# A change to a kernel

A Trainium2 kernel in raw Bass. Each change is traced through the code before it is run; then its result is given, and at the end why.

## The inputs

From the reference program:

~~~python
kernel_name = 'mk_adaln_d1_jaxref_r4_a2eb44'
~~~

The reference program's inputs, by name, type and shape:

~~~text
L0_attn_x: float32 [8, 1024, 256]
L0_attn_wq: float32 [256, 256]
L0_attn_aq: float32 [16, 256]
L0_attn_bq: float32 [256, 16]
L0_attn_wk: float32 [256, 256]
L0_attn_ak: float32 [16, 256]
L0_attn_bk: float32 [256, 16]
L0_attn_wv: float32 [256, 256]
L0_attn_av: float32 [16, 256]
L0_attn_bv: float32 [256, 16]
L0_attn_wo: float32 [256, 256]
L0_attn_ao: float32 [16, 256]
L0_attn_bo: float32 [256, 16]
L0_ffn_Wg: float32 [4, 256]
L0_ffn_bg: float32 [4]
L0_ffn_Wi: float32 [1024, 256]
L0_ffn_Wo: float32 [256, 1024]
L0_ffn_A: float32 [4, 4, 256]
L0_ffn_B: float32 [4, 1024, 4]
L0_c: float32 [8, 256]
L0_wmod: float32 [256, 1536]
~~~

## The kernel

This version passes the check below. Parts that the changes do not touch are left out, as marked.

~~~python
from contextlib import ExitStack
import concourse.bass as bass
from concourse import mybir
F32 = mybir.dt.float32
BF16 = mybir.dt.bfloat16
I32 = mybir.dt.int32
ALU = mybir.AluOpType
ACT = mybir.ActivationFunctionType
AX = mybir.AxisListType
P = 128
DH = 16
HG = 4
SPLIT = 6
Q_PARTS = (0, 0, 1, 1, 0, 2)
K_PARTS = (0, 1, 0, 1, 2, 0)
KS = SPLIT * DH
BIG = -3.0e38
LN_EPS = 1e-5
RSQRT_SEED = float(0x5F3759DF)
GATE_MIN = 0.25
DENSE = frozenset("su t1 pj vp ct op t2 rt rx mt rb fa wa ce nm".split())
GOES_ON = {"fa": "fb", "wa": "w"}
def attention_units():
    return [(c, kt) for c in range(2) for kt in range(4 * (c + 1))]
UNITS = attention_units()
NU = len(UNITS)
GROUPS = 4
MAX_BANKS = 3
SCORE_BANKS = 2
NM_UNIT = NU - 3
HALF_READ = (7, NU - 1)
VG_UNIT = 8
V_FREE = (GROUPS - 2) * NU + VG_UNIT + 1
V_NEEDED = (GROUPS - 1) * NU + VG_UNIT
def max_steps():
    steps = []
    for qt in range(8):
        if qt >= 4:
            steps += [(h, 1, qt, 0) for h in range(HG)]
        heads = {0: [4], 1: [2, 2] if qt < 4 else [2, 1, 1]}.get(qt % 4, [1] * HG)
        steps += [(sum(heads[:i]), n, qt, qt // 4) for i, n in enumerate(heads)]
    assert len(steps) % MAX_BANKS == 0
    return steps
def unit_queries(c, kt):
    q0 = max(kt * P, c * 512)
    return q0, (c + 1) * 512 - q0
def score_steps(slot, c, kt):
    n = unit_queries(c, kt)[1]
    heads = {128: 4, 256: 2}.get(n, 1)
    return [("qk", slot, c, kt, h, heads) for h in range(0, HG, heads)]
def max_keys(qt, chunk):
    return min((qt + 1) * P - chunk * 512, 512)
def pe_cost(step):
    if step[0] == "mx":
        _, _, _, heads, qt, chunk = step
        return (max_keys(qt, chunk) + P * (qt // 4 == chunk)) * heads / 2.4
    return {"ct": 300, "op": 1750, "t1": 300, "t2": 300, "rt": 1000, "rx": 200, "mt": 500, "rb": 300,
            "pj": 1750, "vp": 1750, "fa": 1950, "fb": 250, "wa": 1750, "w": 1750, "ce": 450, "nm": 850}.get(step[0], 0)
def body_plan(pre, post, lead):
    queue = []
    def put(unit, *steps):
        queue.extend((unit, (s,)) for s in steps)
    early = [("pj", w, ot, half) for ot in range(2) for half in range(2) for w in "qk"]
    early.insert(4, ("ps", 0))
    late = [("vp", i) for i in range(4)]
    if post:
        put(1, ("ce", GROUPS - 1, 1))
    if pre:
        put(0, ("ls1",))
    if post:
        put(1, *[("ct", i) for i in range(4)])
    if pre:
        put(1, ("ln1",))
    if post:
        put(2, *[("op", i) for i in range(4)])
    if pre:
        put(3, *[("t1", i) for i in range(4)], ("xin",))
        put(4, *early[:5])
    if post:
        put(9, ("ls2",), ("ln2",))
# ... lines 81 to 94 left out
    elif pre:
        put(V_FREE, *late)
    unit_cost = [8 * 512 / 2.4 if kt < 4 * c else 8 * (512 - 128 * (kt % 4)) / 2.4 for c, kt in UNITS]
    row_maxima = [3, 4, 4, 4, 4, 5, 5, 5, 5, 0, 0, 0]
    parts_left = pre
    fixed = 8 * pe_cost(("ce",)) + 4 * pe_cost(("nm",))
    total = GROUPS * (sum(unit_cost) + sum(pe_cost(("mx", 0, *s)) for s in max_steps())) + fixed
    total += sum(pe_cost(s) for _, q in queue for s in q)
    spent = 0.0
# ... lines 104 to 106 left out
    for u in range(GROUPS * NU):
# ... lines 108 to 113 left out
        if k in (5, 1) and u > 1:
            pinned.append(("ce", g, 0) if k == 5 else ("ce", g - 1, 1))
        fillers = []
        first = sum(row_maxima[:k])
        mx = [("mx", (g + 1) % 2, *s) for s in max_steps()[first:first + row_maxima[k]]] if more else []
# ... lines 119 to 154 left out
def relus_covered(steps):
    steps = list(steps)
    for i in range(len(steps) - 1):
        if steps[i][0] == steps[i + 1][0] == "fb":
            near = [j for j in range(i + 2, len(steps)) if steps[j][0] in ("mx", "qk")]
            if near:
                steps.insert(i + 1, steps.pop(near[0]))
    return steps
def hidden_quads(half):
    return [(("fa", half, ft), ("fa", half, ft + 1), ("fb", half, ft), ("fb", half, ft + 1))
            for ft in range(0, 8, 2)]
# ... lines 166 to 173 left out
    mx = [("mx", 0, *s) for s in max_steps()]
# ... lines 175 to 177 left out
    plan += [("ms",), ("ps", 1), ("nm", 0)] + score_steps(0, *UNITS[0])
    return plan
def epilogue_plan():
    plan = [("xl",), ("ce", GROUPS - 1, 1)] + [("ct", i) for i in range(4)] + [("op", i) for i in range(4)]
    plan += [("ls2",), ("ln2",)] + [("t2", i) for i in range(4)] + [("rt",), ("rx",), ("ro",)]
    plan += [("mt", v) for v in range(2)] + [("rb", half) for half in range(2)]
    for half in range(2):
        for quad in hidden_quads(half):
            plan += quad
        plan += [s for t in range(4) for s in (("wa", half, t), ("w", half, t))]
    return plan
N_PROJECTION_SETUP = 9
N_SETUP = 19
# ... lines 191 to 222 left out
def walk(eng, batches, run, late=None):
    counts = {}
    bank_next = [0]
    def phase(plan, it):
        steps, bank_next[0] = with_banks(plan, bank_next[0])
        held_back = []
        for s, bank in steps:
            def done(name, now=dict(counts)):
                return now.get(name, 0)
            if held_back and s[0] not in ("mx", "pv", "qk"):
                run(*held_back.pop())
            if s[0] == late:
                held_back.append((s, done, it, bank))
            else:
                run(s, done, it, bank)
                if held_back and s[0] == "mx":
                    run(*held_back.pop())
            for n in tallied(s, bank):
                counts[n] = counts.get(n, 0) + 1
    phase(prologue_plan(), -1)
    phase(body_plan(pre=True, post=False, lead=True), 0)
    for it in range(1, batches - 1):
        phase(body_plan(pre=True, post=True, lead=True), it)
    phase(body_plan(pre=False, post=True, lead=False), batches - 1)
    phase(epilogue_plan(), batches)
def after(eng, sem, value):
    if value > 0:
        eng.wait_ge(sem, value)
def adaln_block(nc, x, wq, aq, bq, wk, ak, bk, wv, av, bv, wo, ao, bo, Wg, bg, Wi, Wo, A, Bm, c, wmod, out):
    NB, S, D = x.shape
    R = aq.shape[0]
    F = Wi.shape[0]
    E, RK, _ = A.shape
    T = S // P
    KC = D // P
    FT = F // P
    HB = S // 2
    LORA_SCALE = 1.0 / R
    SCORE_SCALE = float(DH) ** -0.5
    assert (S, D, R, F, E * RK, NB) == (1024, 256, DH, 1024, DH, 8)
    x_t = x.rearrange("b (t p) d -> b p t d", p=P)
    out_t = out.rearrange("b (t p) d -> b t p d", p=P)
    with ExitStack() as ctx:
        def sb(name, shape, dt=F32):
            return ctx.enter_context(nc.sbuf_tensor(name, shape, dt))
        def sem(name):
            return ctx.enter_context(nc.semaphore(name))
        ident = sb("ident", [P, P])
        ident_b = sb("ident_b", [P, P], BF16)
        causal_b = sb("causal_b", [P, P], BF16)
        w_t = sb("w_t", [P, 4, KC, D])
        wi_t = sb("wi_t", [P, KC, F])
        wo_t = sb("wo_t", [P, FT, D])
        rout_t = sb("rout_t", [P, KC, 32])
        b_stack = sb("b_stack", [P, F], BF16)
        bg_b = sb("bg_b", [P, E])
        prio = sb("prio", [P, T, E])
        mod_t = sb("mod_t", [P, NB, 8])
        mod1 = sb("mod1", [P, 4])
        mod2 = sb("mod2", [P, 4])
        gates_b = sb("gates_b", [P, 2 * D])
        xin = sb("xin", [P, T, D])
        x1 = sb("x1", [P, T, D])
        h_t = sb("h_t", [P, KC, S])
        ctx_n = sb("ctx_n", [P, T, D])
        c_t = sb("c_t", [P, KC, S])
        v_st = sb("v_st", [P, T, D])
        v_g = sb("v_g", [P, 2, T, HG, 32])
        q_part = sb("q_part", [P, 2, 3, S], BF16)
        k_part = sb("k_part", [P, 2, 3, S], BF16)
        rest = sb("rest", [P, 2, HB])
        q_st = sb("q_st", [P, 2, HG, S], BF16)
        k_st = sb("k_st", [P, 2, HG, S], BF16)
        probs = sb("probs", [P, 2, HG, HB])
        o_sb = sb("o_sb", [P, 2, HB])
        hid = sb("hid", [P, FT, HB])
        second = sb("second", [P, 2, HB])
        ob = sb("ob", [P, 2, D])
        ratio_b = sb("ratio_b", [P, 2, HB])
        low_st = sb("low_st", [P, 2, S], BF16)
        low_w = sb("low_w", [P, 2, T, SPLIT, DH], BF16)
        rout_sb = sb("rout_sb", [P, D])
        m_row = sb("m_row", [8, S], BF16)
        negm = sb("negm", [P, T, HG])
        negm_left = sb("negm_left", [P, T - 4, HG])
        m_w = sb("m_w", [P, T, HG, 2], BF16)
        rsum = sb("rsum", [P, 4, HG])
        stats = sb("stats", [P, T, 6])
        fence = sb("fence", [P, 4])
# ... lines 312 to 343 left out
        st = ctx.enter_context(nc.psum_tensor("st", [P, SCORE_BANKS, HB], F32))
        ov = ctx.enter_context(nc.psum_tensor("ov", [P, HB], F32))
        mxs = ctx.enter_context(nc.psum_tensor("mxs", [P, MAX_BANKS, HB], F32))
        dense = ctx.enter_context(nc.psum_tensor("dense", [P, 2, HB], F32))
        def dense_bank(bank):
            db = dense[:, bank or 0, :]
            return db, db.bitcast(BF16)
        of_group = [s[2:5] for u in UNITS for s in score_steps(0, *u)]
        assert len(of_group) % SCORE_BANKS == 0
        def score_bank(ch, kt, h0):
            return of_group.index((ch, kt, h0)) % SCORE_BANKS
        def evacuated(eng, done):
            for i in range(2):
                after(eng, dense_free[i], done(f"bank{i}"))
        q_d, k_d = (nc.dram_tensor(f"{w}_parts_scratch", [2, P, 3, S], BF16, kind="Internal").ap() for w in "qk")
        gates_d = nc.dram_tensor("gates_scratch", [NB, 2 * D], F32, kind="Internal").ap()
# ... lines 360 to 363 left out
        expert_in = sem("expert_in")
        zeroed = sem("zeroed")
        consts_ready = sem("consts_ready")
        ones_ready = sem("ones_ready")
        gates_out = sem("gates_out")
        setup_chain = sem("setup_chain")
        cond_exp = sem("cond_exp")
        xin_in = sem("xin_in")
        x1_in = sem("x1_in")
        gates_in = sem("gates_in")
        norm1_ready = sem("norm1_ready")
        norm2_ready = sem("norm2_ready")
        norm_chain = sem("norm_chain")
        dense_full = sem("dense_full")
        dense_free = [sem(f"dense_free{i}") for i in range(2)]
        base_full = sem("base_full")
        relu_done = sem("relu_done")
        part1_ready = sem("part1_ready")
        rest_ready = sem("rest_ready")
        part2_ready = sem("part2_ready")
        part3_ready = sem("part3_ready")
        stack_in = [[sem(f"stack_in{s}{half}") for half in range(2)] for s in range(2)]
        parts_out = [sem(f"parts_out{i}") for i in range(2)]
        max_full = sem("max_full")
        max_free = sem("max_free")
        negm_split = sem("negm_split")
        negm_ready = sem("negm_ready")
        negm_hi = sem("negm_hi")
        m_row_in = sem("m_row_in")
        scores_ready = sem("scores_ready")
        exp_done = sem("exp_done")
        fenced = sem("fenced")
        masked = sem("masked")
        vg_ready = sem("vg_ready")
        pv_done = sem("pv_done")
        ov_free = sem("ov_free")
        rsum_ready = sem("rsum_ready")
        x1_ready = sem("x1_ready")
        route_chain = sem("route_chain")
        route_diff = sem("route_diff")
        route_exp = sem("route_exp")
        route_ready = sem("route_ready")
        hid_ready = sem("hid_ready")
        out_scaled = sem("out_scaled")
        out_ready = sem("out_ready")
        out_done = [sem(f"out_done{i}") for i in range(2)]
        WNAMES = "qkvo"
        NORM_LINKS = 2 * T + 1 + 2 + 3 * 3
        ROUTE_LINKS = 23
        block = ctx.enter_context(nc.Block())
        @block.sync
        def _(sp):
            sp.dma_start(c_raw[0:NB, :], c).then_inc(cond_in, 16)
            sp.dma_start(wmod_sb, wmod.rearrange("(k p) n -> p k n", p=P)).then_inc(wmod_in, 16)
            sp.dma_start(xin[:, :, :], x_t[0]).then_inc(xin_in, 16)
            sp.wait_ge(zeroed, 2)
            for m, (w, a, b) in enumerate(((wq, aq, bq), (wk, ak, bk), (wv, av, bv), (wo, ao, bo))):
                sp.dma_start(w_raw[:, m], w.rearrange("(t p) d -> p t d", p=P)).then_inc(projections_in, 16)
# ... lines 422 to 431 left out
            def run(step, done, it, bank):
                kind, *a = step
                db, db_b = dense_bank(bank)
                if kind == "xin":
                    after(sp, dense_full, done("full"))
                    sp.dma_start(xin[:, :, :], x_t[(it + 2) % NB]).then_inc(xin_in, 16)
                elif kind == "xl":
# ... lines 439 to 442 left out
                elif kind == "ps":
                    ot = a[0]
                    sp.wait_ge(part3_ready, done("pj"))
                    for s in range(2):
                        for half in range(2):
                            after(sp, stack_in[s][half], done(f"rs{s}{half}") * (2 * SPLIT * 16))
                    for dst, src in ((q_d, q_part), (k_d, k_part)):
                        sp.dma_start(dst[ot], src[:, ot, :, :]).then_inc(parts_out[ot], 16)
                elif kind == "rs":
                    slot, half, g = a
                    ot, lower = divmod(g, 2)
                    after(sp, scores_ready, done("qk"))
                    sp.wait_ge(parts_out[ot], done(f"ps{ot}") * (2 * 16))
                    rows = slice(lower * HG * DH, (lower + 1) * HG * DH)
                    cols = slice(half * HB, (half + 1) * HB)
                    for s in range(SPLIT):
                        for dst, src, part in ((q_st, q_d, Q_PARTS[s]), (k_st, k_d, K_PARTS[s])):
                            heads = src[ot, rows, part, cols].rearrange("(j d) n -> d j n", j=HG)
                            sp.dma_start(dst[s * DH:(s + 1) * DH, slot, :, cols],
                                         heads).then_inc(stack_in[slot][half], 16)
                elif kind == "nm":
                    sp.wait_ge(dense_free[bank], done(f"bank{bank}") + 1)
                    for j in range(HG):
                        sp.dma_start(q_st[KS:KS + 2, a[0], j, :], m_row[2 * j:2 * j + 2, :]).then_inc(m_row_in, 16)
                elif kind == "w":
                    half, t = a
                    sp.wait_ge(out_ready, done("w") + 2)
                    sp.dma_start(out_t[it - 1, 4 * half + t], ob[:, t % 2, :]).then_inc(out_done[t % 2], 16)
            walk(sp, NB, run)
            for s in out_done:
                sp.wait_ge(s, 16 * (NB * T // 2 + 1))
        @block.gpsimd
        def _(pool):
            nc.gpsimd.memset(fence[:, 0:3], 0.0).then_inc(consts_ready, 1)
            nc.gpsimd.memset(a_pad, 0.0).then_inc(zeroed, 1)
            nc.gpsimd.memset(r_raw[0:32, :], 0.0).then_inc(zeroed, 1)
            nc.gpsimd.memset(bt_pad, 0.0).then_inc(zeroed, 1)
            nc.gpsimd.memset(ident[:, :], 0.0).then_inc(zeroed, 1)
            nc.gpsimd.memset(causal_b[:, :], 0.0).then_inc(zeroed, 1)
            pool.wait_ge(zeroed, 5)
            nc.gpsimd.affine_select(out=ident[:, :], in_=ident[:, :], compare_op=ALU.not_equal, fill=1.0,
                                    base=0, pattern=[[-1, P]], channel_multiplier=1).then_inc(zeroed, 1)
            pool.wait_ge(zeroed, 6)
            nc.gpsimd.tensor_copy(ident_b[:, :], ident[:, :]).then_inc(consts_ready, 1)
            nc.gpsimd.affine_select(out=causal_b[:, :], in_=causal_b[:, :], compare_op=ALU.is_ge, fill=BIG,
                                    base=0, pattern=[[-1, P]], channel_multiplier=1).then_inc(consts_ready, 1)
            nc.gpsimd.memset(v_g[:, :, :, :, :], 0.0).then_inc(zeroed, 1)
            pool.wait_ge(zeroed, 7)
            nc.gpsimd.memset(v_g[:, :, :, :, DH:DH + 1], 1.0).then_inc(consts_ready, 1)
            for e in range(E):
                nc.gpsimd.memset(prio[:, :, e:e + 1], float(E - e)).then_inc(consts_ready, 1)
            pool.wait_ge(consts_ready, 8)
            nc.gpsimd.memset(k_st[KS:KS + 2, :, :, :], 1.0).then_inc(ones_ready, 1)
            pool.wait_ge(ones_ready, 1)
            for i in range(2):
                nc.gpsimd.memset(ob[:, i, :], 0.0).then_inc(out_done[i], 16)
            nc.gpsimd.memset(fence[:, 0:1], 0.0).then_inc(out_ready, 1)
            def run(step, done, it, bank):
                kind, *a = step
                if kind == "qk":
                    slot, ch, kt, h0, heads = a
                    if kt // 4 == ch and h0 + heads == HG:
                        par = UNITS.index((ch, kt)) % 2
                        pool.wait_ge(exp_done, done("qk") + 1)
                        after(pool, fenced, done("qk diagonal"))
                        nc.gpsimd.tensor_tensor(fence[:, 0:1], fence[:, 1:2], fence[:, 2:3],
                                                ALU.mult).then_inc(fenced, 1)
                        tri = probs[:, par, :, 0:P]
                        nc.gpsimd.affine_select(
                            out=tri, in_=tri, compare_op=ALU.is_ge, fill=0.0, base=0,
                            pattern=[[0, HG], [1, P]], channel_multiplier=-1).then_inc(masked, 1)
                elif kind == "pj":
                    which, ot, half = a
                    dst = (q_part if which == "q" else k_part)[:, ot, :, half * HB:(half + 1) * HB]
                    par = 0 if which == "q" else 1
                    pool.wait_ge(part2_ready, done("pj") + 1)
                    nc.gpsimd.tensor_tensor(dst[:, 2, :], rest[:, par, :], dst[:, 1, :],
                                            ALU.subtract).then_inc(part3_ready, 1)
                elif kind == "fb":
                    half, ft = a
                    pool.wait_ge(dense_free[bank], done(f"bank{bank}"))
                    nc.gpsimd.tensor_tensor(hid[:, ft, :], hid[:, ft, :], second[:, ft % 2, :],
                                            ALU.add).then_inc(hid_ready, 1)
                elif kind == "w":
                    half, t = a
                    pool.wait_ge(dense_free[bank], done(f"bank{bank}"))
                    nc.gpsimd.tensor_tensor(ob[:, t % 2, :], ob[:, t % 2, :], x1[:, 4 * half + t, :],
                                            ALU.add).then_inc(out_ready, 1)
            walk(pool, NB, run)
        @block.tensor
        def _(pe):
            def setup(i, db, db_b):
                if i == 0:
                    pe.wait_ge(consts_ready, 8)
                    pe.wait_ge(setup_chain, 3)
                    for k in range(KC):
                        last = nc.tensor.transpose(db[:, k * NB:(k + 1) * NB], c_sil[0:NB, k * P:(k + 1) * P],
                                                   ident[0:NB, 0:NB])
                elif i == 1:
                    pe.wait_ge(wmod_in, 16)
                    for n, piece in enumerate((0, 1, 2, 3, 6, 7, 8, 9)):
                        for k in range(KC):
                            last = nc.tensor.matmul(db[:, n * NB:(n + 1) * NB],
                                                    wmod_sb[:, k, piece * P:(piece + 1) * P], cond_t[:, k, :],
                                                    start=(k == 0), stop=(k == KC - 1))
# ... lines 548 to 553 left out
                elif i <= 4:
                    pe.wait_ge(projections_in, 12 * 16)
                    for n in range(2):
                        for t in range(KC):
                            last = nc.tensor.matmul(db[0:R, n * D + t * P:n * D + (t + 1) * P],
                                                    b_raw[:, 2 * (i - 3) + n, t, :], ident[:, :],
                                                    start=True, stop=True)
                elif i <= 8:
                    m = i - 5
                    for k in range(KC):
                        for t in range(KC):
                            o = db[:, k * D + t * P:k * D + (t + 1) * P]
                            nc.tensor.matmul(o, w_raw[:, m, t, k * P:(k + 1) * P], ident[:, :],
                                             start=True, stop=False)
                            last = nc.tensor.matmul(o, a_pad[:, m, k * P:(k + 1) * P],
                                                    bt_pad[:, m, t * P:(t + 1) * P], start=False, stop=True)
                elif i <= 12:
                    pe.wait_ge(ffn_in, 4 * 16)
                    pe.wait_ge(ones_ready, 1)
                    k, half = divmod(i - 9, 2)
                    for t in range(4):
                        last = nc.tensor.transpose(db[:, t * P:(t + 1) * P],
                                                   wi_raw[:, 4 * half + t, k * P:(k + 1) * P], ident[:, :])
                elif i <= 16:
                    for n in range(2):
                        for t in range(KC):
                            ft = 2 * (i - 13) + n
                            last = nc.tensor.transpose(db[:, n * D + t * P:n * D + (t + 1) * P],
                                                       wo_raw[:, t, ft * P:(ft + 1) * P], ident[:, :])
                elif i == 17:
                    pe.wait_ge(expert_in, 16 * (1 + E))
                    for k in range(KC):
                        last = nc.tensor.transpose(db[:, k * 32:(k + 1) * 32], r_raw[0:32, k * P:(k + 1) * P],
                                                   ident[0:32, 0:32])
                elif i == 18:
                    pe.wait_ge(setup_chain, 17)
                    for t in range(FT):
                        last = nc.tensor.transpose(db_b[0:KS, t * P:(t + 1) * P],
                                                   eb_w[:, t].rearrange("p s n -> p (s n)"), ident_b[:, :])
                return last
            def turned(db, f):
                for t in range(4):
                    last = nc.tensor.transpose(db[:, t * P:(t + 1) * P], f(t), ident[:, :])
                return last
            def run(step, done, it, bank):
                kind, *a = step
                db, db_b = dense_bank(bank)
                if kind == "mx":
                    slot, h0, heads, qt, chunk = a
                    n = max_keys(qt, chunk)
                    k0 = chunk * HB
                    bank_m = max_steps().index(tuple(a[1:])) % MAX_BANKS
                    after(pe, max_free, done("mx") - MAX_BANKS + 1)
                    for part in range(1 + qt // 4):
                        pe.wait_ge(stack_in[slot][part], done(f"rs{slot}{part}") * (2 * SPLIT * 16))
                    for j in range(heads):
                        last = nc.tensor.matmul(mxs[:, bank_m, j * n:(j + 1) * n],
                                                q_st[0:KS, slot, h0 + j, qt * P:(qt + 1) * P],
                                                k_st[0:KS, slot, h0 + j, k0:k0 + n], start=True, stop=True)
                        if qt // 4 == chunk:
                            last = nc.tensor.matmul(mxs[:, bank_m, (j + 1) * n - P:(j + 1) * n], ident_b[:, :],
                                                    causal_b[:, :], start=False, stop=True, skip_group_check=True)
                    last.then_inc(max_full, 1)
                elif kind == "qk":
                    slot, ch, kt, h0, heads = a
                    q0, n = unit_queries(ch, kt)
                    if (ch, kt, h0) == (*UNITS[0], 0):
                        pe.wait_ge(m_row_in, done("nm") * (HG * 16))
                    after(pe, exp_done, done("qk") - SCORE_BANKS + 1)
                    for j in range(heads):
                        last = nc.tensor.matmul(st[:, score_bank(ch, kt, h0), j * n:(j + 1) * n],
                                                k_st[0:KS + 2, slot, h0 + j, kt * P:(kt + 1) * P],
                                                q_st[0:KS + 2, slot, h0 + j, q0:q0 + n], start=True, stop=True)
                    last.then_inc(scores_ready, 1)
                elif kind == "pv":
                    slot, ch, kt = a
                    q0, n = unit_queries(ch, kt)
                    par = UNITS.index((ch, kt)) % 2
                    if kt == 0:
                        after(pe, ov_free, done("ov"))
                        pe.wait_ge(vg_ready, done("vg"))
                    pe.wait_ge(exp_done, done("scored") + len(score_steps(slot, ch, kt)))
                    if kt // 4 == ch:
                        pe.wait_ge(masked, done("pv diagonal") + 1)
                    for j in range(HG):
                        last = nc.tensor.matmul(ov[32 * j:32 * j + 32, HB - n:HB], v_g[:, slot, kt, j, :],
                                                probs[:, par, j, 0:n],
                                                start=(kt == 0), stop=(kt == 4 * ch + 3))
                    last.then_inc(pv_done, 1)
                elif kind == "fb":
                    half, ft = a
                    pe.wait_ge(relu_done, done("fb") + 1)
                    nc.tensor.matmul(db[:, :], b_stack[0:KS, ft * P:(ft + 1) * P],
                                     low_st[0:KS, 1, half * HB:(half + 1) * HB], start=False, stop=True,
                                     skip_group_check=True).then_inc(dense_full, 1)
                elif kind == "w":
                    half, t = a
                    for ft in range(FT // 2, FT):
                        if t == 0 and ft in (FT // 2, FT - 2):
                            pe.wait_ge(hid_ready, done("fb") - (2 if ft < FT - 2 else 0))
                        last = nc.tensor.matmul(db[:, 0:D], hid[:, ft, t * P:(t + 1) * P], wo_t[:, ft, :],
                                                start=False, stop=(ft == FT - 1))
                    last.then_inc(dense_full, 1)
                elif kind in DENSE:
                    if step[0:2] in (("su", 1), ("su", 5), ("ct", 0), ("op", 0)) or kind in ("rt", "rx") or step in (
                            ("pj", "q", 0, 0), ("fa", 0, 0)):
                        evacuated(pe, done)
                    else:
                        after(pe, dense_free[bank], done(f"bank{bank}"))
                    if kind == "su":
# ... lines 664 to 686 left out
                    elif kind == "nm":
                        pe.wait_ge(negm_split, done("ms"))
                        for t in range(T):
                            last = nc.tensor.transpose(db_b[0:2 * HG, t * P:(t + 1) * P],
# ... lines 691 to 734 left out
        def _(act):
            def setup(i, db, db_b, done):
                if i == 0:
                    act.wait_ge(cond_in, 16)
                    nc.scalar.activation(c_sig[0:NB, :], c_raw[0:NB, :], ACT.Exp, scale=-1.0).then_inc(cond_exp, 1)
                act.wait_ge(dense_full, done("full") + 1)
                if i == 0:
                    return nc.scalar.copy(cond_t, db[:, 0:KC * NB].rearrange("p (k b) -> p k b", k=KC))
# ... lines 743 to 762 left out
            def run(step, done, it, bank):
                kind, *a = step
                db, db_b = dense_bank(bank)
                if kind == "qk":
# ... lines 767 to 772 left out
                    nc.scalar.activation(probs[:, par, h0:h0 + heads, 0:n],
                                         st[:, score_bank(ch, kt, h0), 0:heads * n].rearrange("p (j q) -> p j q", q=n),
                                         ACT.Exp, scale=SCORE_SCALE).then_inc(exp_done, 1)
                    return
                if kind == "ov":
# ... lines 778 to 792 left out
                if kind == "fa":
# ... lines 794 to 796 left out
                    return
                act.wait_ge(dense_full, done("full") + 1)
                if kind in ("t1", "t2"):
                    k, half = divmod(a[0], 2)
                    dst, mod = (h_t, mod1) if kind == "t1" else (c_t, mod2)
                    nc.scalar.activation(dst[:, k, half * HB:(half + 1) * HB], db[:, :], ACT.Identity,
                                         scale=mod[:, 2 + k:3 + k], bias=mod[:, k:k + 1]).then_inc(dense_free[bank], 1)
                elif kind == "pj":
                    which, ot, half = a
# ... lines 806 to 808 left out
                    after(act, parts_out[ot], done(f"ps{ot}") * (2 * 16))
                    nc.scalar.copy(dst[:, 0, :], db[:, :]).then_inc(part1_ready, 1)
                elif kind == "vp":
                    after(act, vg_ready, done("vg"))
                    nc.scalar.copy(v_st[:, 2 * a[0]:2 * a[0] + 2, :],
                                   db[:, :].rearrange("p (t d) -> p t d", t=2)).then_inc(dense_free[bank], 1)
                elif kind == "ct":
                    k, half = divmod(a[0], 2)
                    nc.scalar.copy(c_t[:, k, half * HB:(half + 1) * HB], db[:, :]).then_inc(dense_free[bank], 1)
                elif kind == "rt":
                    nc.scalar.copy(rout_sb[:, :], db[:, 0:D]).then_inc(dense_free[bank], 1)
# ... lines 820 to 823 left out
                elif kind == "nm":
                    nc.scalar.copy(m_row[:, :], db_b[0:2 * HG, :]).then_inc(dense_free[bank], 1)
            walk(act, NB, run)
        @block.vector
        def _(dve):
            links = {"setup": 0}
            def setup_link(ins):
                links["setup"] += 1
                ins.then_inc(setup_chain, 1)
                dve.wait_ge(setup_chain, links["setup"])
            def setup_before():
                dve.wait_ge(cond_exp, 1)
                setup_link(nc.vector.tensor_scalar_add(c_sig[0:NB, :], c_sig[0:NB, :], 1.0))
                setup_link(nc.vector.reciprocal(c_sig[0:NB, :], c_sig[0:NB, :]))
                setup_link(nc.vector.tensor_tensor(c_sil[0:NB, :], c_sig[0:NB, :], c_raw[0:NB, :], ALU.mult))
                setup_link(nc.vector.memset(negm[:, :, :], 0.0))
            def setup_expert():
                dve.wait_ge(expert_in, 16 * (1 + E))
                setup_link(nc.vector.tensor_copy(eb_w[:, :, 0, :], eb_raw))
                setup_link(nc.vector.tensor_tensor(eb_rest, eb_raw, eb_w[:, :, 0, :], ALU.subtract))
                setup_link(nc.vector.tensor_copy(eb_w[:, :, 1, :], eb_rest))
                setup_link(nc.vector.tensor_tensor(eb_w[:, :, 4, :], eb_rest, eb_w[:, :, 1, :], ALU.subtract))
                setup_link(nc.vector.tensor_copy(eb_w[:, :, 2, :], eb_w[:, :, 0, :]))
                setup_link(nc.vector.tensor_copy(eb_w[:, :, 3, :], eb_w[:, :, 1, :]))
                setup_link(nc.vector.tensor_copy(eb_w[:, :, 5, :], eb_w[:, :, 0, :]))
            def setup_gates():
# ... lines 850 to 859 left out
                setup_link(nc.vector.scalar_tensor_tensor(
                    out=gate_raw[0:NB, :], in0=gate_sgn[0:NB, :], scalar=-1.0, in1=gate_abs[0:NB, :],
                    op0=ALU.add, op1=ALU.mult))
            def norm_stats(src, n):
                links = n * NORM_LINKS
                for t in range(T):
                    nc.vector.bn_stats(stats[:, t, :], src[:, t, :]).then_inc(norm_chain, 1)
                dve.wait_ge(norm_chain, links + T)
                nc.vector.memset(fence[:, 3:4], 0.0)
                for t in range(T):
                    nc.vector.bn_aggr(mv[:, t, :], stats[:, t, :]).then_inc(norm_chain, 1)
            def normalise(src, dst, n, ready):
                k = [2 * T]
                def link(ins):
                    k[0] += 1
                    ins.then_inc(norm_chain, 1)
                    dve.wait_ge(norm_chain, n * NORM_LINKS + k[0])
# ... lines 877 to 892 left out
            def route(n, it):
                k = [0]
                def link(ins):
                    k[0] += 1
                    ins.then_inc(route_chain, 1)
                    dve.wait_ge(route_chain, n * ROUTE_LINKS + k[0])
                d, ex, v, sel1, d2, v2, sel2, wt = (rv[:, i] for i in range(8))
                top, s1, m2, s2, total, w1, r = (rs_[:, i] for i in range(7))
                def wide(s):
                    return s.unsqueeze(2).broadcast_to([P, T, E])
# ... lines 903 to 918 left out
                dve.wait_ge(route_exp, n + 1)
                link(nc.vector.tensor_reduce(total, ex, axis=AX.X, op=ALU.add))
                link(nc.vector.reciprocal(w1, total))
                link(nc.vector.tensor_tensor(wt, ex, sel2, ALU.mult))
                link(nc.vector.tensor_reduce(r, wt, axis=AX.X, op=ALU.add))
                link(nc.vector.tensor_copy(ratio_w[:, :, :], r.unsqueeze(2).broadcast_to([P, T, P])))
                link(nc.vector.tensor_tensor(d2, sel2, sel1, ALU.subtract))
# ... lines 926 to 933 left out
                link(last)
                full = lowf[:, :, :, :].rearrange("p v t n -> p (v t) n")
                left = lowr[:, :, :, :].rearrange("p v t n -> p (v t) n")
                stack = low_w[:, :, :, :, :].rearrange("p v t s n -> p (v t) s n")
                nvt = 2 * T
                link(nc.vector.tensor_copy(stack[:, :, 0:2, :], full.unsqueeze(2).broadcast_to([P, nvt, 2, DH])))
                nc.vector.tensor_copy(stack[:, :, 4, :], full).then_inc(route_chain, 1)
                k[0] += 1
                link(nc.vector.tensor_tensor(left, full, stack[:, :, 0, :], ALU.subtract))
                link(nc.vector.tensor_copy(stack[:, :, 2:4, :], left.unsqueeze(2).broadcast_to([P, nvt, 2, DH])))
                assert k[0] == ROUTE_LINKS, k[0]
                nc.vector.tensor_tensor(stack[:, :, 5, :], left, stack[:, :, 2, :],
                                        ALU.subtract).then_inc(route_ready, 1)
            def run(step, done, it, bank):
# ... lines 948 to 954 left out
                        dve.wait_ge(consts_ready, 8)
                    elif a[0] == N_PROJECTION_SETUP:
                        setup_expert()
                elif kind == "ls1":
                    dve.wait_ge(xin_in, 16 * (done("ls1") + 1))
                    norm_stats(xin, done("ls1") + done("ls2"))
                elif kind == "ln1":
                    nc.vector.tensor_copy(mod1[:, :], mod_t[:, it + 1, 0:4] if isinstance(it, int)
                                          else mod_t[:, bass.ds(it + 1, 1), 0:4].rearrange("p b n -> p (b n)"))
                    normalise(xin, xin, done("ln1") + done("ln2"), norm1_ready)
                elif kind == "ls2":
                    dve.wait_ge(x1_ready, done("op"))
                    norm_stats(x1, done("ls1") + done("ls2"))
                elif kind == "ln2":
                    nc.vector.tensor_copy(mod2[:, :], mod_t[:, it - 1, 4:8] if isinstance(it, int)
                                          else mod_t[:, bass.ds(it - 1, 1), 4:8].rearrange("p b n -> p (b n)"))
                    normalise(x1, x2n, done("ln1") + done("ln2"), norm2_ready)
                elif kind == "ro":
                    evacuated(dve, done)
                    route(done("ro"), it)
                elif kind == "mx":
                    slot, h0, heads, qt, chunk = a
                    n = max_keys(qt, chunk)
                    dve.wait_ge(max_full, done("mx") + 1)
                    src = mxs[:, max_steps().index(tuple(a[1:])) % MAX_BANKS, 0:heads * n].rearrange("p (j k) -> p j k", k=n)
                    dst = negm[:, qt] if chunk == qt // 4 else negm_left[:, qt - 4]
                    nc.vector.tensor_reduce(dst[:, h0:h0 + heads], src, axis=AX.X, op=ALU.max,
                                            negate=True).then_inc(max_free, 1)
                elif kind == "vg":
                    g = a[0]
                    if g == 0:
                        evacuated(dve, done)
                    after(dve, pv_done, done("pv") - VG_UNIT - 1)
                    nc.vector.tensor_copy(
                        v_g[:, g % 2, :, :, 0:DH],
                        v_st[:, :, HG * DH * g:HG * DH * (g + 1)].rearrange("p t (j d) -> p t j d", j=HG)
                    ).then_inc(vg_ready, 1)
                elif kind == "ms":
                    dve.wait_ge(max_free, done("mx"))
                    nc.vector.tensor_tensor(negm[:, 4:T, :], negm[:, 4:T, :], negm_left[:, :, :],
                                            ALU.min).then_inc(negm_ready, 1)
                    dve.wait_ge(negm_ready, done("ms") + 1)
                    nc.vector.tensor_copy(m_w[:, :, :, 0], negm[:, :, :]).then_inc(negm_hi, 1)
                    dve.wait_ge(negm_hi, done("ms") + 1)
                    nc.vector.tensor_tensor(m_w[:, :, :, 1], negm[:, :, :], m_w[:, :, :, 0],
                                            ALU.subtract).then_inc(negm_split, 1)
                elif kind == "pj":
                    which, ot, half = a
                    dst = (q_part if which == "q" else k_part)[:, ot, :, half * HB:(half + 1) * HB]
                    par = 0 if which == "q" else 1
                    dve.wait_ge(part1_ready, done("pj") + 1)
                    after(dve, part3_ready, done("pj") - 1)
                    nc.vector.tensor_tensor(rest[:, par, :], db[:, :], dst[:, 0, :],
                                            ALU.subtract).then_inc(dense_free[bank], 1)
                    dve.wait_ge(dense_free[bank], done(f"bank{bank}") + 1)
                    nc.vector.tensor_copy(dst[:, 1, :], rest[:, par, :]).then_inc(part2_ready, 1)
                elif kind == "ce":
                    g, ch = a
                    dve.wait_ge(dense_full, done("full") + 1)
                    o = db[:, :].rearrange("p (q j e) -> p q j e", q=4, j=HG)
                    nc.vector.reciprocal(rsum[:, :, :], o[:, :, :, DH]).then_inc(rsum_ready, 1)
                    dve.wait_ge(rsum_ready, done("ce") + 1)
                    nc.vector.tensor_tensor(
                        ctx_n[:, 4 * ch:4 * ch + 4, HG * DH * g:HG * DH * (g + 1)].rearrange(
                            "p q (j d) -> p q j d", j=HG),
                        o[:, :, :, 0:DH], rsum[:, :, :].unsqueeze(3).broadcast_to([P, 4, HG, DH]),
                        ALU.mult).then_inc(dense_free[bank], 1)
                elif kind == "op":
                    i = a[0]
                    if i == 0:
                        dve.wait_ge(gates_in, 16 * done("xl"))
                        dve.wait_ge(x1_in, 16 * done("xl"))
                    dve.wait_ge(dense_full, done("full") + 1)
                    if i >= 2:
                        dve.wait_ge(x1_ready, done("op") - 1)
# ... lines 1030 to 1034 left out
                    nc.vector.tensor_tensor(x1[:, 2 * i:2 * i + 2, :], x1[:, 2 * i:2 * i + 2, :], scaled,
                                            ALU.add).then_inc(x1_ready, 1)
                elif kind == "rx":
                    dve.wait_ge(dense_full, done("full") + 1)
                    for s in range(2):
                        last = nc.vector.tensor_copy(
# ... lines 1041 to 1043 left out
                elif kind == "fb":
                    half, ft = a
                    dve.wait_ge(dense_full, done("full") + 1)
                    if (half, ft) >= (0, 2):
                        dve.wait_ge(hid_ready, done("fb") - 1)
                    nc.vector.scalar_tensor_tensor(out=second[:, ft % 2, :], in0=db[:, :], scalar=0.0,
                                                   in1=ratio_b[:, half, :], op0=ALU.max,
                                                   op1=ALU.mult).then_inc(dense_free[bank], 1)
                elif kind == "w":
                    half, t = a
                    dve.wait_ge(dense_full, done("full") + 1)
                    dve.wait_ge(out_done[t % 2], 16 * (done(f"w{t % 2}") + 1))
                    nc.vector.scalar_tensor_tensor(out=ob[:, t % 2, :], in0=db[:, 0:D],
# ... lines 1057 to 1060 left out
_INS = ["L0_attn_x", "L0_attn_wq", "L0_attn_aq", "L0_attn_bq", "L0_attn_wk", "L0_attn_ak", "L0_attn_bk",
        "L0_attn_wv", "L0_attn_av", "L0_attn_bv", "L0_attn_wo", "L0_attn_ao", "L0_attn_bo", "L0_ffn_Wg",
        "L0_ffn_bg", "L0_ffn_Wi", "L0_ffn_Wo", "L0_ffn_A", "L0_ffn_B", "L0_c", "L0_wmod"]
def kernel(**inputs):
# ... lines 1065 to 1069 left out
    for name in _INS:
        a = np.ascontiguousarray(inputs[name])
        arrays[f"in_{name}"] = a
        args.append(nc.dram_tensor(f"in_{name}", a.shape, mybir.dt.from_np(a.dtype), kind="ExternalInput").ap())
    x = inputs["L0_attn_x"]
    args.append(nc.dram_tensor("out_x", x.shape, F32, kind="ExternalOutput").ap())
# ... lines 1076 to 1079 left out
~~~

## The check

Each version is built for the chip and then run in the instruction-level simulator with its race detector on. The run must end, and the outputs must be finite and agree with the reference within bounds. A version can fail by a data race, a semaphore race, a deadlock, NaN or inf, wrong values, a read of memory that it has not written, or a refusal by the build. The simulator fills memory that was never written with NaN and refuses most reads of bytes that still belong to an earlier tile.

## Change 1, to the kernel above

~~~diff
--- before.py
+++ after.py
@@ -15,6 +15,7 @@
 K_PARTS = (0, 1, 0, 1, 2, 0)
 KS = SPLIT * DH
 BIG = -3.0e38
+FAR = 3.0e38
 LN_EPS = 1e-5
 RSQRT_SEED = float(0x5F3759DF)
 GATE_MIN = 0.25
@@ -53,7 +54,7 @@
 def pe_cost(step):
     if step[0] == "mx":
         _, _, _, heads, qt, chunk = step
-        return (max_keys(qt, chunk) + P * (qt // 4 == chunk)) * heads / 2.4
+        return max_keys(qt, chunk) * heads / 2.4
     return {"ct": 300, "op": 1750, "t1": 300, "t2": 300, "rt": 1000, "rx": 200, "mt": 500, "rb": 300,
             "pj": 1750, "vp": 1750, "fa": 1950, "fb": 250, "wa": 1750, "w": 1750, "ce": 450, "nm": 850}.get(step[0], 0)
 def body_plan(pre, post, lead):
@@ -269,7 +270,7 @@
             return ctx.enter_context(nc.semaphore(name))
         ident = sb("ident", [P, P])
         ident_b = sb("ident_b", [P, P], BF16)
-        causal_b = sb("causal_b", [P, P], BF16)
+        mask_b = sb("mask_b", [P, HB], BF16)
         w_t = sb("w_t", [P, 4, KC, D])
         wi_t = sb("wi_t", [P, KC, F])
         wo_t = sb("wo_t", [P, FT, D])
@@ -387,7 +388,6 @@
         max_full = sem("max_full")
         max_free = sem("max_free")
         negm_split = sem("negm_split")
-        negm_ready = sem("negm_ready")
         negm_hi = sem("negm_hi")
         m_row_in = sem("m_row_in")
         scores_ready = sem("scores_ready")
@@ -478,13 +478,13 @@
             nc.gpsimd.memset(r_raw[0:32, :], 0.0).then_inc(zeroed, 1)
             nc.gpsimd.memset(bt_pad, 0.0).then_inc(zeroed, 1)
             nc.gpsimd.memset(ident[:, :], 0.0).then_inc(zeroed, 1)
-            nc.gpsimd.memset(causal_b[:, :], 0.0).then_inc(zeroed, 1)
+            nc.gpsimd.memset(mask_b[:, :], 0.0).then_inc(zeroed, 1)
             pool.wait_ge(zeroed, 5)
             nc.gpsimd.affine_select(out=ident[:, :], in_=ident[:, :], compare_op=ALU.not_equal, fill=1.0,
                                     base=0, pattern=[[-1, P]], channel_multiplier=1).then_inc(zeroed, 1)
             pool.wait_ge(zeroed, 6)
             nc.gpsimd.tensor_copy(ident_b[:, :], ident[:, :]).then_inc(consts_ready, 1)
-            nc.gpsimd.affine_select(out=causal_b[:, :], in_=causal_b[:, :], compare_op=ALU.is_ge, fill=BIG,
+            nc.gpsimd.affine_select(out=mask_b[:, HB - P:HB], in_=mask_b[:, HB - P:HB], compare_op=ALU.is_ge, fill=BIG,
                                     base=0, pattern=[[-1, P]], channel_multiplier=1).then_inc(consts_ready, 1)
             nc.gpsimd.memset(v_g[:, :, :, :, :], 0.0).then_inc(zeroed, 1)
             pool.wait_ge(zeroed, 7)
@@ -610,9 +610,6 @@
                         last = nc.tensor.matmul(mxs[:, bank_m, j * n:(j + 1) * n],
                                                 q_st[0:KS, slot, h0 + j, qt * P:(qt + 1) * P],
                                                 k_st[0:KS, slot, h0 + j, k0:k0 + n], start=True, stop=True)
-                        if qt // 4 == chunk:
-                            last = nc.tensor.matmul(mxs[:, bank_m, (j + 1) * n - P:(j + 1) * n], ident_b[:, :],
-                                                    causal_b[:, :], start=False, stop=True, skip_group_check=True)
                     last.then_inc(max_full, 1)
                 elif kind == "qk":
                     slot, ch, kt, h0, heads = a
@@ -976,10 +973,22 @@
                     slot, h0, heads, qt, chunk = a
                     n = max_keys(qt, chunk)
                     dve.wait_ge(max_full, done("mx") + 1)
-                    src = mxs[:, max_steps().index(tuple(a[1:])) % MAX_BANKS, 0:heads * n].rearrange("p (j k) -> p j k", k=n)
-                    dst = negm[:, qt] if chunk == qt // 4 else negm_left[:, qt - 4]
-                    nc.vector.tensor_reduce(dst[:, h0:h0 + heads], src, axis=AX.X, op=ALU.max,
-                                            negate=True).then_inc(max_free, 1)
+                    full = mxs[:, max_steps().index(tuple(a[1:])) % MAX_BANKS, 0:heads * n]
+                    if chunk < qt // 4:
+                        nc.vector.tensor_reduce(negm_left[:, qt - 4, h0:h0 + heads],
+                                                full.rearrange("p (j k) -> p j k", k=n), axis=AX.X, op=ALU.max,
+                                                negate=True).then_inc(max_free, 1)
+                    else:
+                        if chunk:
+                            left = max_steps().index((h0 + heads - 1, 1, qt, 0))
+                            dve.wait_ge(max_free, done("mx") - max_steps().index(tuple(a[1:])) + left + 1)
+                        for j in range(heads):
+                            least = negm_left[:, qt - 4, h0 + j:h0 + j + 1] if chunk else FAR
+                            last = nc.vector.tensor_tensor_reduce(
+                                out=full[:, j * n:(j + 1) * n], in0=full[:, j * n:(j + 1) * n],
+                                in1=mask_b[:, HB - n:HB], scale=-1.0, scalar=least, op0=ALU.add, op1=ALU.min,
+                                accum_out=negm[:, qt, h0 + j:h0 + j + 1])
+                        last.then_inc(max_free, 1)
                 elif kind == "vg":
                     g = a[0]
                     if g == 0:
@@ -991,9 +1000,6 @@
                     ).then_inc(vg_ready, 1)
                 elif kind == "ms":
                     dve.wait_ge(max_free, done("mx"))
-                    nc.vector.tensor_tensor(negm[:, 4:T, :], negm[:, 4:T, :], negm_left[:, :, :],
-                                            ALU.min).then_inc(negm_ready, 1)
-                    dve.wait_ge(negm_ready, done("ms") + 1)
                     nc.vector.tensor_copy(m_w[:, :, :, 0], negm[:, :, :]).then_inc(negm_hi, 1)
                     dve.wait_ge(negm_hi, done("ms") + 1)
                     nc.vector.tensor_tensor(m_w[:, :, :, 1], negm[:, :, :], m_w[:, :, :, 0],
~~~

### Trace

1. Hunks in order.
 - `FAR = 3.0e38` is added.
 - `pe_cost` for "mx" loses the `P * (qt // 4 == chunk)` term.
 - `causal_b [P, P]` becomes `mask_b [P, HB]` in BF16.
 - Semaphore `negm_ready` goes.
 - The Pool memset and `affine_select` move to `mask_b`.
 - PE "mx" loses its masking matmul into `mxs`.
 - DVE "mx" gets two branches: the old reduction into `negm_left`, or a wait on `max_free` followed by `tensor_tensor_reduce`, which writes `mxs` in place and accumulates into `negm`.
 - DVE "ms" loses its minimum and the `negm_ready` wait.

2. Plan cost. `max_steps()` gives 1+2+4+4 steps for qt 0..3, then 5, 7, 8, 8, which is 39 in all. This divides by 3 and equals 3+4·4+5·4 from `row_maxima`. The cost changes only `total` and filler placement; the order of "mx" steps is unchanged. All engines call the same plan functions, so printed counts stay consistent. The placement loop in `body_plan` is left out, so whether a filler moves too far cannot be checked. The printed earliest units and `V_FREE` do not depend on cost.

3. Space. `mask_b` takes 512·2 = 1024 bytes per partition against 256, a growth of 768. The printed tensors before the change sum as follows:
 - up to and including `gates_b`, 30384;
 - seven 8192-byte tensors bring 87728;
 - the two part tensors 112304, `rest` 116400, the two stacks 149168, `probs` 165552, `o_sb` 169648, `hid` 186032, `second` 190128, `ob` 192176;
 - `ratio_b`, `low_st`, `low_w`, `rout_sb` and `m_row` bring 206512, and the small ones 207104.

 After the change this is 207872 of about 208 KiB. The allocations on lines 312 to 343 are left out, and names such as `rv`, `lowf` and `ratio_w` may be views or tensors. The total cannot be formed. The printed part leaves about 5,000 bytes, so this stays a small open risk.

4. Mask contents and order. `zeroed` reaches 5 after the memsets of `a_pad`, `r_raw`, `bt_pad`, `ident` and `mask_b`, so `pool.wait_ge(zeroed, 5)` covers the memset. The select touches columns 384..511 only, leaving zeros in 0..383. `consts_ready` still totals 8: fence, `ident_b`, mask, ones in `v_g`, and four `prio` writes. Who orders DVE's new read? PE setup 0 executes `pe.wait_ge(consts_ready, 8)` before any "mx" matmul, and DVE waits on `max_full` from those matmuls. All of `mask_b` is therefore written before the first read.

5. Mask alignment. For qt=0, n=128 and the slice is `mask_b[:, 384:512]`, the triangle itself. For qt=2, n=384 and the slice starts at 128: 256 zeros, then the triangle over the diagonal keys. For qt=7 with chunk 1, n=512 and the whole row is used. The select keeps partition − column ≥ 0, meaning query ≥ key, as the removed matmul placed it at `(j + 1) * n - P`. Alignment holds.

6. Arithmetic. The operands name (score + mask)·(−1), reduced with min from `least`. A masked entry becomes about +3e38, below fp32's maximum. The diagonal is always unmasked, so min returns −max of the allowed scores. With chunk 1, `least` is `negm_left`, already negated by `negate=True`, so the result equals the removed `ALU.min` of both. With chunk 0, `FAR` is not smaller than any real score. The Trainium skill does not say how this builder call applies `scale` and the seed; the argument names fit this reading.

7. Operand legality. `in0` is the only PSUM tensor input; `in1` is SBUF bf16. The PSUM output is fp32, satisfying the 4-byte write rule in the Trainium skill's PSUM page. The pointer scalar is `[P, 1]` fp32 in SBUF. All operands start at partition 0, so the Vector page's quadrant hang needs two SBUF tensor inputs that are not present here. In-place use has identical patterns for `out` and `in0`, and different heads use disjoint columns.

8. Is `negm_left` written before it is read as a scalar? That page warns that a Vector read-after-write without a semaphore between two consecutive operations gives a stale per-partition scalar, and adds that AWS's compiler treats a same-engine read-after-write as needing a semaphore, so the wait matters. For qt=4 the left steps have indices 11..14 and the diagonal step is 15 with h0=0, heads=4: `left` = 14. In round g, `done("mx")` = 39g+15, and the wait is 39g+15−15+14+1 = 39g+15, reached when step 14 completes. For qt=5 the left steps are 16..19 and diagonals are 20, 21, 22 with heads 2, 1, 1: `left` is 17, 18, 19 and the waits are 39g+18, 39g+19, 39g+20. The last, qt=7 head 3, has index 38 and left index 34: wait 39g+35. Every value is at most `done("mx")`, already issued ahead on DVE, so no deadlock arises. Only DVE increments `max_free`, in FIFO queue order, so no different increment meets the wait.

9. Bank reuse. Only the last head carries `then_inc(max_free, 1)`. Could PE overwrite a bank while an earlier head runs? The Vector queue is strict FIFO, and the DRAIN section states that the next operation starts only after the pipe empties, with held exceptions concerning starts. The last head follows the others on the same datapath. For step m PE waits for m−2 increments, the release of step m−3 in the same bank. Concurrent steps use other banks, so PE and DVE do not collide. The next matmul has `start=True`, so values written in place cannot be accumulated.

10. Removed PE matmul. `last` now comes from the score matmul, still set for every head; each uses `start=True, stop=True` with nothing accumulating afterwards. `max_full` still rises once per step.

11. "ms". `dve.wait_ge(max_free, done("mx"))` covers all `negm` accumulations before `m_w` is computed, so dropping the `negm_ready` link removes a wait together with its producer. No printed use of `negm_ready` or `causal_b` remains. Next-round writes to `negm` and `negm_left` are ordered after their readers by the `max_free` wait here and by the `max_full` wait, since PE's "nm" waits for `negm_split` before the next round's "mx" matmuls.

12. Forecast. No certain fault appears. The riskiest access is the pointer read of `negm_left`, closed by the `max_free` wait using `left + 1`. Remaining doubt lies in the hidden filler placement, unseen SBUF allocations and the builder's treatment of `tensor_tensor_reduce`. The version is expected to pass.

Verdict before the run: it passes the check (chance of passing: 75 in 100).

### Result

The version passed the check. It also gave the right result on a Trainium2 chip.

## Why change 1 passed

A near version failed with a data race:

~~~text
RaceCondition: Single-core race (core 0)
READ(negm_left) without proper synchronization with prior op WRITE(negm_left) which is DVE instruction #107, but this READ is only synchronized with DVE instructions through #106.
Prior Instruction I-20727 : DVE TensorReduce wait:S[max_full]>=14 out=[dt.float32@negm_left_set+2:[[16, 128], [1, 1]]] in=[dt.float32@mxs_set+512:[[1536, 128], [512, 1], [1, 512]]] op=AluOpType.max axis=AxisListType.X negate=True  update:S[max_free]++1
[cut]
~~~

From that version to this one:

~~~diff
--- before.py
+++ after.py
@@ -981,5 +981,6 @@
                     else:
                         if chunk:
-                            dve.wait_ge(max_free, done("mx") - (HG - 1))
+                            left = max_steps().index((h0 + heads - 1, 1, qt, 0))
+                            dve.wait_ge(max_free, done("mx") - max_steps().index(tuple(a[1:])) + left + 1)
                         for j in range(heads):
                             least = negm_left[:, qt - 4, h0 + j:h0 + j + 1] if chunk else FAR
~~~

The easiest place to break is the pointer scalar `least = negm_left[:, qt - 4, h0 + j:h0 + j + 1]`. It reads what an earlier `tensor_reduce` on the same engine wrote, and the Vector page says that a per-partition scalar which the next instruction reads this way without a semaphore is stale. The race detector asks for the wait across other Vector instructions too.

The line `left = max_steps().index((h0 + heads - 1, 1, qt, 0))` finds the left step of the last head being read, and the following wait asks for that step's own `max_free` increment. For qt=4 the left steps are 11 to 14 and the diagonal step is 15, so round 0 waits for 15, which includes head 3.

The near version waited for `done("mx") - (HG - 1)`, which is 12 and by itself guarantees step 11 only. `after(pe, max_free, done("mx") - MAX_BANKS + 1)` adds one more: PE's matmuls for step 15 wait for 13 increments, so DVE's wait on `max_full` also covers step 12. Its message names the writer: `max_full>=14` is step 13, and `negm_left_set+2` is qt=4, head 2. The reading instruction is cut, but `least` is the only printed read of `negm_left` after the change, and it takes this element only in the diagonal step of qt=4 at j=2. Head 1 is step 12, which PE's bank wait covers, and this fits the message's "through #106".

The old offset was also short by one for each qt=5 diagonal step (for step 20, 17 against 18), but there PE's bank wait, 18 for step 20, makes up the missing one. It was right for qt=6 and qt=7, where every diagonal step holds one head. The rule comes from that page and the message.

The trace in hindsight. The forecast was right. Step 8 decided it: its waits of 39g+15 for qt=4, 39g+18 to 39g+20 for qt=5 and 39g+35 for the last step recount correctly.

Step 9 is false in "starts only after the pipe empties, with held exceptions": the Vector page says held instructions wait for all earlier ones, and a next operation that is not held starts earlier. Its bank count, m−2 increments, is right.

Step 3's sum of 207872 recounts, but the total rested on left-out allocations; the build now settles that it fits. Step 2's placement rested on left-out lines, and step 6's reading of `scale` and the seed was a guess from names. The correct outputs show that neither did harm in this run.

To carry over. When a reduction takes an earlier same-engine result as its per-partition scalar, compute the semaphore value of the last producer it reads for every grouping of heads. A fixed offset that fits one-head steps falls short where a step covers several heads or comes at another distance.
